# A change to a kernel

A Trainium2 kernel in Tile for eight cores. Each change is traced through the code before it is run; then its result is given, and at the end why.

## The inputs

From the reference program:

~~~python
kernel_name = 'mk_recurrent_d1_jaxref_r8_e1f749'
~~~

The reference program's inputs, by name, type and shape, before any split over the cores:

~~~text
L0_attn_hidden_states: bfloat16 [4, 256, 512]
L0_attn_in_proj_w: bfloat16 [18560, 512]
L0_attn_conv_w: bfloat16 [10240, 1, 4]
L0_attn_conv_b: bfloat16 [10240]
L0_attn_dt_bias: bfloat16 [128]
L0_attn_D: bfloat16 [128]
L0_attn_norm_w: bfloat16 [8192]
L0_attn_out_proj_w: bfloat16 [512, 8192]
L0_ffn_gate_w: bfloat16 [16, 512]
L0_ffn_u: bfloat16 [896, 512]
L0_ffn_g: bfloat16 [896, 512]
L0_ffn_d: bfloat16 [512, 896]
~~~

## The kernel

This version passes the check below.

~~~python
import numpy as np
import concourse.bass as bass
import concourse.tile as tile
from concourse import mybir
BF = mybir.dt.bfloat16
F16 = mybir.dt.float16
F32 = mybir.dt.float32
ACT = mybir.ActivationFunctionType
ALU = mybir.AluOpType
AX = mybir.AxisListType
ENG = mybir.EngineType
PSUM = bass.MemoryType.PSUM
EPS = 1e-5
GROUPS = [list(range(8))]
def input_shard_spec():
    c8 = ("core_a", "core_b", "hbm")
    return {
        "L0_attn_dt_bias": (c8,),
        "L0_attn_D": (c8,),
        "L0_attn_norm_w": (c8,),
        "L0_attn_out_proj_w": (None, c8),
        "L0_ffn_u": (c8, None),
        "L0_ffn_g": (c8, None),
        "L0_ffn_d": (None, c8),
    }
def kernel(tc, ins, outs):
    nc = tc.nc
    out = outs[0]
    X = ins["L0_attn_hidden_states"][:, :, :].rearrange("b s h -> (b s) h")
    W = ins["L0_attn_in_proj_w"]
    CW = ins["L0_attn_conv_w"][:, :, :].rearrange("c o k -> c (o k)")
    CB_ = ins["L0_attn_conv_b"]
    V, S, G, T = nc.vector, nc.scalar, nc.gpsimd, nc.tensor
    import ml_dtypes
    bf = ml_dtypes.bfloat16
    p = np.arange(128)
    NPK = 224 + 32 + 112 + 16 + 40 + 32
    pack = np.zeros((8, 128, NPK), bf)
    for c in range(8):
        pack[c, :, 0:224] = ((np.arange(224)[None, :] - 96) > (p % 32)[:, None]).astype(bf)
        ni = np.zeros((128, 32), np.float32)
        ni[p, p % 32] = -float(2 ** 24)
        pack[c, :, 224:256] = ni.astype(bf)
        for e in range(2):
            pack[c, 2 * c + e, 256 + e * 56:256 + (e + 1) * 56] = 1.0
        d64 = np.zeros((128, 16), np.float16)
        d64[p, p % 16] = 64.0
        pack[c, :, 368:384] = d64.view(bf)
        f = np.zeros((128, 20), np.float32)
        f[:, 0] = -(16 * c + (p % 16) + 1) / 64.0
        f[:, 1] = -(((p // 16) % 2).astype(np.float32))
        f[:, 2:18] = 16 - np.arange(16)
        pack[c, :, 384:424] = f.view(bf)
        pack[c, :, 424:456] = (ni != 0).astype(bf)
    pack_d = nc.inline_tensor(pack.reshape(8 * 128, NPK), name="packc")
    ident_d = nc.inline_tensor(np.eye(128).astype(bf), name="identc")
    from contextlib import ExitStack
    es = ExitStack()
    with es:
        cp = es.enter_context(tc.sbuf_pool(name="const", bufs=1))
        wa = es.enter_context(tc.sbuf_pool(name="worka", bufs=2))
        def sb(shape, dt, name):
            return cp.tile(shape, dt, name=name)
        wk = es.enter_context(tc.sbuf_pool(name="late", bufs=2))
        ees = ExitStack()
        ep = ees.enter_context(tc.sbuf_pool(name="early", bufs=1))
        mm = es.enter_context(tc.tile_pool(name="mm", bufs=2, space=PSUM))
        cy = es.enter_context(tc.tile_pool(name="cy", bufs=2, space=PSUM))
        sgp = es.enter_context(tc.tile_pool(name="sg", bufs=1, space=PSUM))
        rot = [0]
        def etile(shape, dt, name):
            r = rot[0] % 4
            rot[0] += 1
            return sgp.tile(shape, dt, name=name, tag="seg%d" % r)
        man = ExitStack()
        man.enter_context(tc.manual_schedule(engines={ENG.Activation, ENG.PE, ENG.SP, ENG.DVE}))
        def eb(shape, dt, name):
            return ep.tile(shape, dt, name=name)
        wke = ees.enter_context(tc.sbuf_pool(name="earlyw", bufs=2))
        S.preload_act_table_set("natural_log_exp_and_others")
        xt = eb([128, 8, 512], BF, "xt")
        xv = X.rearrange("(t p) h -> p t h", p=128)
        ident = sb([128, 128], BF, "ident")
        nc.sync.dma_start(out=xt[:, 0:2, :], in_=xv[:, 0:2, :])
        S.dma_start(out=ident[:], in_=ident_d[:, :])
        pid = nc.partition_id()
        dn = eb([128, 4, 112], BF, "dn")
        pk = sb([128, NPK], BF, "pk")
        cw = sb([128, 10, 4], BF, "cw")
        rows = eb([18, 128], BF, "rows")
        dtb = sb([128, 1], BF, "dtb")
        Db = sb([128, 16], BF, "Db")
        xo = sb([128, 8, 64], BF, "xo")
        g1 = bass.ds(pid, 1)
        dtT = eb([128, 4, 16], BF, "dtT")
        WT = sb([128, 4, 19 * 128], BF, "WT")
        xrT = eb([128, 4, 1024], BF, "xrT")
        uT = sb([128, 4, 112], BF, "uT")
        gT = sb([128, 4, 112], BF, "gT")
        gwT = sb([128, 4, 16], BF, "gwT")
        WoT = sb([128, 8, 512], BF, "WoT")
        def wload(i, n, r0, gs, r1=0):
            src = W[bass.ds(pid * gs + (r0 + r1), n), :]
            nc.sync.dma_start_transpose(out=WT[:, :, 128 * i:128 * i + n], in_=src)
        nc.sync.dma_start_transpose(out=dtT[:], in_=W[bass.ds(pid * 16 + 18432, 16), :])
        S.dma_start(out=xt[:, 2:4, :], in_=xv[:, 2:4, :])
        S.dma_start(out=xt[:, 4:8, :], in_=xv[:, 4:8, :])
        wload(0, 128, 16384, 128)
        wload(1, 128, 17408, 128)
        wload(2, 256, 8192, 1024)
        wload(4, 256, 8192, 1024, 256)
        wload(6, 512, 8192, 1024, 512)
        wload(10, 512, 0, 1024)
        wload(14, 512, 0, 1024, 512)
        with tc.manual_schedule(engines={ENG.Pool}):
            G.dma_start(out=pk[:], in_=pack_d[bass.ds(pid * 128, 128), :])
            G.dma_start(out=dtb[:], in_=ins["L0_attn_dt_bias"][:].unsqueeze(0).to_broadcast([8, 16]).unsqueeze(2))
            G.dma_start(out=cw[:, 0:2, :], in_=CW[8192:10240, :].rearrange("(t g p) k -> g p t k", t=2, g=8)[g1])
            G.dma_start(out=cw[:, 2:10, :], in_=CW[0:8192, :].rearrange("(g t p) k -> g p t k", g=8, t=8)[g1])
            G.dma_start(out=rows[0:2, :], in_=CB_[8192:10240].rearrange("(t g p) -> g t p", t=2, g=8)[g1])
            G.dma_start(out=rows[2:10, :], in_=CB_[0:8192].rearrange("(g t p) -> g t p", g=8, t=8)[g1])
            G.dma_start(out=rows[10:18, :], in_=ins["L0_attn_norm_w"][:].rearrange("(t p) -> t p", p=128))
            G.dma_start(out=dn[:], in_=ins["L0_ffn_d"][:, :].rearrange("(t p) k -> p t k", p=128))
            G.dma_start(out=Db[:], in_=ins["L0_attn_D"][:].unsqueeze(0).to_broadcast([128, 16]))
        zst = pk[:, 0:224]
        nit = pk[:, 224:256]
        es_t = pk[0:16, 256:368]
        d64t = pk[:, 368:384].bitcast(F16)
        av = pk[:, 384:424].bitcast(F32)
        rank_t = av[:, 2:18]
        eye32 = pk[:, 424:456]
        ones_c = sb([128, 128], BF, "ones_c")
        V.memset(ones_c[:], 1.0)
        mhalf = sb([128, 1], F32, "mhalf")
        V.memset(mhalf[:], -0.5)
        DI = sb([128, 16, 128], BF, "DI")
        wst = sb([128, 4, 10, 32], BF, "wst")
        Ks = sb([128, 4, 2590], BF, "Ks")
        dpool = es.enter_context(tc.tile_pool(name="bounce", bufs=2, space=bass.MemoryType.DRAM))
        xc = sb([128, 8, 256], BF, "xc")
        G.affine_select(out=DI[:], in_=Db[:].unsqueeze(2).to_broadcast([128, 16, 128]),
                        pattern=[[0, 16], [1, 128]], compare_op=ALU.is_equal, fill=0.0, base=0, channel_multiplier=-1)
        G.dma_start(out=xo[:], in_=xv[:, :, bass.ds(pid * 64, 64)])
        Pps = [sb([128, 10, 259], BF, "Pp%d" % z) for z in range(2)]
        for z in range(2):
            V.memset(Pps[z][:, :, 0:3], 0.0)
        xnT = sb([128, 4, 1024], BF, "xnT")
        st6 = sb([128, 8, 6], F32, "st6")
        mv = sb([128, 8, 2], F32, "mv")
        lnr = sb([128, 8], F32, "lnr")
        lnb = sb([128, 8], F32, "lnb")
        def cpy(eng, o, i):
            if eng == "v":
                V.tensor_copy(o, i)
            elif eng == "g":
                G.tensor_copy(o, i)
            else:
                S.copy(o, i)
        def ln_stats(t0, t1):
            for t in range(t0, t1):
                V.bn_stats(out=st6[:, t, :], in_=xt[:, t, :])
            for t in range(t0, t1):
                V.bn_aggr(out=mv[:, t, :], in_=st6[:, t, :])
        def ln_rs(t0, t1):
            n = t1 - t0
            ve = wke.tile([128, 8], F32, name="ve", tag="ve", bufs=3)
            V.tensor_scalar(ve[:, 0:n], mv[:, t0:t1, 1], EPS, None, ALU.add)
            S.activation(ve[:, 0:n], ve[:, 0:n], ACT.Ln)
            S.activation(lnr[:, t0:t1], ve[:, 0:n], ACT.Exp, scale=-0.5)
        def ln_b(t0, t1):
            V.scalar_tensor_tensor(lnb[:, t0:t1], mv[:, t0:t1, 0], -1.0, lnr[:, t0:t1], ALU.mult, ALU.mult)
        his = {}
        def ln_hi(t):
            hi = wke.tile([128, 2, 512], BF, name="hi", tag="hi", bufs=4)
            for j in range(2):
                V.tensor_scalar(hi[:, j, :], xt[:, t + j, :], lnr[:, t + j:t + j + 1], lnb[:, t + j:t + j + 1], ALU.mult, ALU.add)
            his[t] = hi
        def ln_t(t, eng):
            ttrans(his[t][:], xnT, t, eng)
        def ttrans(src, dst, t, eng):
            ps = etile([128, 4, 256], BF, "tp")
            for k in range(4):
                for j in range(2):
                    T.transpose(ps[:, k, 128 * j:128 * j + 128], src[:, j, 128 * k:128 * k + 128], ident[:])
            cpy(eng, dst[:, :, 128 * t:128 * t + 256], ps[:])
        sgs, xtok, bct = {}, {}, {}
        def inproj(b, i0, ps):
            for c in range(2):
                for k in range(4):
                    T.matmul(ps[:, c, :], lhsT=WT[:, k, 128 * (i0 + c):128 * (i0 + c) + 128],
                             rhs=xnT[:, k, 256 * b:256 * b + 256],
                             start=(c == 0 and k == 0), stop=(c == 1 and k == 3), skip_group_check=True)
        def a_in(b, i0, eng="v"):
            ps = mm.tile([128, 2, 256], F32, name="ip", tag="mm")
            inproj(b, i0, ps)
            cpy(eng, Pps[b % 2][:, i0:i0 + 2, 3:259], ps[:])
        bns = {}
        def a_ksw(b, i0, i1):
            n = 259 * (i1 - i0)
            dr = dpool.tile([128, n], BF, name="bn%d" % i0, tag="bn%d" % i0)
            sv = Pps[b % 2][:].rearrange("p i t -> p (i t)")
            nc.sync.dma_start(out=dr[:], in_=sv[:, 259 * i0:259 * i1])
            bns[b, i0] = dr
        def a_ks(b, i0, i1):
            a_ksw(b, i0, i1)
            a_ksr(b, i0, i1)
        def a_ksr(b, i0, i1):
            n = 259 * (i1 - i0)
            dr = bns[b, i0]
            rv = dr[:].rearrange("(g c) n -> c g n", g=4)
            for k in range(4):
                nc.sync.dma_start(out=Ks[32 * k:32 * k + 32, :, 259 * i0:259 * i1 - 3], in_=rv[:, :, k:n - 3 + k])
        def a_conv(b, i0):
            ps = etile([128, 2, 256], F32, "cv")
            for c in range(2):
                for g in range(4):
                    T.matmul(ps[32 * g:32 * g + 32, c, :], lhsT=wst[:, g, i0 + c, :], rhs=Ks[:, g, 259 * (i0 + c):259 * (i0 + c) + 256],
                             start=(c == 0), stop=(c == 1), skip_group_check=True)
            if i0 == 0:
                bct[b] = wa.tile([128, 2, 256], BF, name="bct", tag="bct")
            for c in range(2):
                o = bct[b][:, c, :] if i0 == 0 else xc[:, i0 - 2 + c, :]
                S.activation(o, ps[:, c, :], ACT.Silu, bias=cbf[:, i0 + c:i0 + c + 1])
        def a_xt(b, ch, eng):
            ps = etile([128, 8, 128], BF, "xtp") if b >= 2 else cy.tile([128, 8, 128], BF, name="xtp", tag="cy")
            for i in range(8):
                T.transpose(ps[:, i, :], xc[:, i, 128 * ch:128 * ch + 128], ident[:])
            xtok[b, ch] = wa.tile([128, 1024], BF, name="xtok", tag="xtok%d" % ch)
            cpy(eng, xtok[b, ch][:], ps[:].rearrange("p i c -> p (i c)"))
        def conv_w():
            ps = cy.tile([128, 4, 10], F32, name="cws", tag="cy")
            for k in range(4):
                for g in range(4):
                    T.matmul(ps[32 * k:32 * k + 32, g, :], lhsT=ident[:, 32 * g:32 * g + 32], rhs=cw[:, :, k],
                             start=(g == 0), stop=(g == 3), skip_group_check=True)
            cws = eb([128, 4, 10], BF, "cws")
            V.tensor_copy(cws[:], ps[:])
            G.tensor_tensor(wst[:], cws[:].unsqueeze(3).to_broadcast([128, 4, 10, 32]),
                            eye32.unsqueeze(1).unsqueeze(1).to_broadcast([128, 4, 10, 32]), ALU.mult)
            ps = cy.tile([128, 18], BF, name="rwt", tag="cy")
            T.transpose(ps[:], rows[:], ident[0:18, 0:18])
            V.tensor_copy(cbf[:], ps[:])
        def a_gate(b, i0):
            if i0 == 0:
                sgs[b] = wa.tile([128, 8, 256], BF, name="sgt", tag="sgt")
            ps = mm.tile([128, 2, 256], F32, name="ig", tag="mm")
            inproj(b, 10 + i0, ps)
            S.activation(sgs[b][:, i0:i0 + 2, :], ps[:], ACT.Silu)
        dtr = eb([128, 1024], F32, "dtr")
        dtbf = sb([128, 1], F32, "dtbf")
        csS = sb([128, 1024], F16, "csS")
        vS = sb([128, 1024], F16, "vS")
        def dt_mm(c0, c1):
            ps = mm.tile([128, 512], F32, name="dtp", tag="mm")
            for k in range(4):
                T.matmul(ps[:, 0:c1 - c0], lhsT=WT[:, k, 18 * 128:19 * 128], rhs=xnT[:, k, c0:c1], start=(k == 0), stop=(k == 3))
            S.activation(dtr[:, c0:c1], ps[:, 0:c1 - c0], ACT.Identity, bias=dtbf[:, 0:1])
        t1 = eb([128, 1024], F32, "t1")
        dtc = eb([128, 1024], F32, "dtc")
        hi16 = eb([128, 1024], F16, "hi16")
        def dt_chain_a(c0, c1):
            s = slice(c0, c1)
            S.activation(t1[:, s], dtr[:, s], ACT.Abs)
            S.activation(t1[:, s], t1[:, s], ACT.Exp, scale=-1.0)
            S.activation(t1[:, s], t1[:, s], ACT.Ln, bias=1.0)
        def dt_chain_m(c0, c1):
            s = slice(c0, c1)
            V.scalar_tensor_tensor(dtc[:, s], dtr[:, s], 0.0, t1[:, s], ALU.max, ALU.add)
            V.tensor_scalar(dtc[:, s], dtc[:, s], 0.001, 100.0, ALU.max, ALU.min)
        def dt_chain_m2(c0, c1):
            s = slice(c0, c1)
            S.activation(t1[:, s], dtc[:, s], ACT.Ln)
            V.tensor_scalar(dtr[:, s], dtc[:, s], av[:, 0:1], None, ALU.mult)
        def dt_chain_b(c0, c1, E):
            cs = dtc
            s = slice(c0, c1)
            for z in range(c0, c1, 128):
                V.tensor_tensor_scan(cs[:, z:z + 128], ones_c[:], dtr[:, z:z + 128], 0.0, ALU.mult, ALU.add)
            if E is V:
                V.tensor_copy(hi16[:, s], cs[:, s])
                V.scalar_tensor_tensor(csS[:, s], hi16[:, s], av[:, 1:2], cs[:, s], ALU.mult, ALU.add)
                V.scalar_tensor_tensor(dtr[:, s], t1[:, s], 1.0 / 64.0, cs[:, s], ALU.mult, ALU.subtract)
                V.tensor_copy(hi16[:, s], dtr[:, s])
                V.scalar_tensor_tensor(vS[:, s], hi16[:, s], av[:, 1:2], dtr[:, s], ALU.mult, ALU.add)
            else:
                G.tensor_scalar(t1[:, s], t1[:, s], 1.0 / 64.0, None, ALU.mult)
                G.tensor_scalar(hi16[:, s], cs[:, s], av[:, 1:2], None, ALU.mult)
                G.tensor_tensor(csS[:, s], hi16[:, s], cs[:, s], ALU.add)
                G.tensor_tensor(dtr[:, s], t1[:, s], cs[:, s], ALU.subtract)
                G.tensor_scalar(hi16[:, s], dtr[:, s], av[:, 1:2], None, ALU.mult)
                G.tensor_tensor(vS[:, s], hi16[:, s], dtr[:, s], ALU.add)
        dT = sb([112, 512], BF, "dT")
        def ffn_w():
            ps = etile([112, 4, 128], BF, "td")
            for k in range(4):
                T.transpose(ps[:, k, :], dn[:, k, :], ident[:])
            V.tensor_copy(dT[:].rearrange("p (k f) -> p k f", k=4), ps[:])
        st = {}
        bc = lambda a: a[:].unsqueeze(2).to_broadcast([128, 8, 16])
        rk = rank_t.unsqueeze(1).to_broadcast([128, 8, 16])
        lgs = eb([128, 8, 16], F32, "lgs")
        gsum = eb([128, 16], F32, "gsum")
        wrT = sb([16, 8, 128], BF, "wrT")
        wr = sb([128, 8, 16], BF, "wr")
        def argtop(lt, nm):
            m = sb([128, 8], F32, "m" + nm)
            V.tensor_reduce(m[:], lt[:], AX.X, ALU.max)
            oh = eb([128, 8, 16], F32, "oh" + nm)
            V.tensor_tensor(oh[:], lt[:], bc(m), ALU.is_equal)
            V.tensor_tensor(oh[:], oh[:], rk, ALU.mult)
            k = sb([128, 8], F32, "k" + nm)
            V.tensor_reduce(k[:], oh[:], AX.X, ALU.max)
            V.tensor_tensor(oh[:], oh[:], bc(k), ALU.is_equal)
            return m, oh
        def router_a():
            lg = cy.tile([128, 9, 16], F32, name="lg", tag="cy")
            for k in range(4):
                T.matmul(lg[:, 8, :], lhsT=ones_c[:], rhs=gwT[:, k, :], start=(k == 0), stop=False, skip_group_check=True)
            for t in range(8):
                for k in range(4):
                    T.matmul(lg[:, t, :], lhsT=xrT[:, k, 128 * t:128 * t + 128], rhs=gwT[:, k, :],
                             start=False, stop=(t == 7 and k == 3), skip_group_check=True)
            V.tensor_copy(gsum[:], lg[:, 8, :])
            V.tensor_tensor(lgs[:], mv[:, :, 0].unsqueeze(2).to_broadcast([128, 8, 16]), gsum[:].unsqueeze(1).to_broadcast([128, 8, 16]), ALU.mult)
            V.tensor_tensor(lgs[:], lg[:, 0:8, :], lgs[:], ALU.subtract)
        def router_b():
            V.tensor_tensor(lgs[:], lgs[:], bc(lnr), ALU.mult)
            m1, oh1 = argtop(lgs, "1")
            st["rt"] = m1, oh1
        def router_b1():
            m1, oh1 = st["rt"]
            lg2 = eb([128, 8, 16], F32, "lg2")
            V.scalar_tensor_tensor(lg2[:], oh1[:], -1e30, lgs[:], ALU.mult, ALU.add)
            m2, oh2 = argtop(lg2, "2")
            e2 = sb([128, 8], F32, "e2")
            V.tensor_tensor(e2[:], m1[:], m2[:], ALU.subtract)
            st["rt"] = e2, oh1, oh2
        def router_b2():
            e2, oh1, oh2 = st["rt"]
            S.activation(e2[:], e2[:], ACT.Tanh, scale=0.5)
            w1 = sb([128, 8], F32, "w1")
            V.tensor_scalar(w1[:], e2[:], 0.5, 0.5, ALU.mult, ALU.add)
            V.tensor_scalar(e2[:], e2[:], -0.5, 0.5, ALU.mult, ALU.add)
            V.tensor_tensor(oh1[:], oh1[:], bc(w1), ALU.mult)
            V.tensor_tensor(oh2[:], oh2[:], bc(e2), ALU.mult)
            V.tensor_tensor(wr[:], oh1[:], oh2[:], ALU.add)
        def router_c():
            ps = etile([16, 8, 128], BF, "twr")
            for t in range(8):
                T.transpose(ps[:, t, :], wr[:, t, :], ident[:])
            V.tensor_copy(wrT[:], ps[:])
        cbf = sb([128, 18], F32, "cbf")
        nwf = cbf[:, 10:18]
        def wout():
            G.tensor_tensor(WoT[:], WoT[:], nwf.unsqueeze(2).to_broadcast([128, 8, 512]), ALU.mult)
        fT = sb([112, 1024], BF, "fT")
        def ffn_h1(hf):
            sl = slice(512 * hf, 512 * hf + 512)
            ps = etile([112, 512], F32, "fg")
            for k in range(4):
                T.matmul(ps[:], lhsT=gT[:, k, :], rhs=xnT[:, k, sl], start=(k == 0), stop=(k == 3))
            S.activation(fT[:, sl], ps[:], ACT.Silu)
            ps2 = etile([112, 512], F32, "fu")
            for k in range(4):
                T.matmul(ps2[:], lhsT=uT[:, k, :], rhs=xnT[:, k, sl], start=(k == 0), stop=(k == 3))
            V.tensor_tensor(fT[:, sl], ps2[:], fT[:, sl], ALU.mult)
        def ffn_h2(hf):
            sl = slice(512 * hf, 512 * hf + 512)
            ps3 = etile([112, 512], F32, "fw")
            T.matmul(ps3[:], lhsT=es_t, rhs=wrT[:].rearrange("p a b -> p (a b)")[:, sl], start=True, stop=True)
            V.tensor_tensor(fT[:, sl], ps3[:], fT[:, sl], ALU.mult)
        def ffn_d(t, eng):
            ps = mm.tile([128, 512], F32, name="fd", tag="mm")
            T.matmul(ps[:], lhsT=fT[:, 128 * t:128 * t + 128], rhs=dT[:], start=True, stop=True)
            cpy(eng, fsend[:, :, t, :], ps[:].rearrange("p (s f) -> p s f", s=8))
        def ffn_x():
            with tc.collective(replica_groups=GROUPS, shared_outs=[frecv[:]], sems=1) as cc:
                (recv,) = cc.sems
                inc = cc.remote_dma_broadcast_einops(
                    frecv[:].rearrange("p r t f -> p r (t f)"), fsend[:].rearrange("p r t f -> p r (t f)"),
                    remote_sem=recv, rearrange="R P S F -> S P R F")
                cc.wait_inc(recv, inc, acquire=[frecv[:]])
        def ffn_sum():
            f4 = xp.tile([128, 4, 8, 64], F32, name="f4", tag="fsx")
            G.tensor_tensor(f4[:], frecv[:, 0:4], frecv[:, 4:8], ALU.add)
            G.tensor_tensor(f4[:, 0:2], f4[:, 0:2], f4[:, 2:4], ALU.add)
            G.tensor_tensor(f4[:, 0], f4[:, 0], f4[:, 1], ALU.add)
            st["fs"] = f4
        def ffn_silu():
            S.activation(gg[:], st["fs"][:, 0], ACT.Silu)
        def s_cb(b):
            bc_t = bct[b]
            cbp = cy.tile([128, 2, 128], F32, name="cbp", tag="cy")
            for ch in range(2):
                T.matmul(cbp[:, ch, :], lhsT=bc_t[:, 0, 128 * ch:128 * ch + 128], rhs=bc_t[:, 1, 128 * ch:128 * ch + 128],
                         start=(ch == 0), stop=(ch == 1), skip_group_check=True)
            cbs = wk.tile([128, 2, 128], BF, name="cbs", tag="cbs")
            V.tensor_copy(cbs[:], cbp[:])
            st["cb", b] = cbs
            btp = cy.tile([128, 128], BF, name="btp", tag="cy")
            T.transpose(btp[:], bc_t[:, 0, 0:128], ident[:])
            bt = wk.tile([128, 128], BF, name="bt", tag="bt")
            V.tensor_copy(bt[:], btp[:])
            st["bt", b] = bt
        def s_seg(b, ch, with_v):
            tk = 256 * b + 128 * ch
            if b >= 2:
                nm = ("L%d" if with_v else "Ch%d") % b
                dst = st["pre", nm, ch] if ("pre", nm, ch) in st else xp.tile([128, 16, 128], BF, name=nm, tag="%s_%d" % (nm, ch))
            else:
                dst = wk.tile([128, 16, 128], BF, name="L" if with_v else "Ch", tag="L" if with_v else "Ch", bufs=2 if with_v else 1)
            st["L" if with_v else "Ch", b, ch] = dst
            banks = [sgp.tile([128, 4, 128], F32, name="seg%d" % r, tag="seg%d" % r) for r in range(4)]
            if with_v:
                for r in range(4):
                    T.matmul(banks[r][:], lhsT=vS[32 * r:32 * r + 32, tk:tk + 128],
                             rhs=d64t[32 * r:32 * r + 32, 4 * r:4 * r + 4].unsqueeze(2).to_broadcast([32, 4, 128]),
                             start=True, stop=False, skip_group_check=True)
                for q in range(4):
                    for r in range(4):
                        T.matmul(banks[r][:, :, 32 * q:32 * q + 32], lhsT=zst[32 * r:32 * r + 32, 96 - 32 * q:224 - 32 * q],
                                 rhs=nit[32 * r:32 * r + 32, :].unsqueeze(1).to_broadcast([32, 4, 32]),
                                 start=False, stop=False, skip_group_check=True)
            for hh in range(4):
                for r in range(4):
                    T.matmul(banks[r][:, hh, :],
                             lhsT=d64t[32 * r:32 * r + 32, 4 * r + hh:4 * r + hh + 1].to_broadcast([32, 128]),
                             rhs=csS[32 * r:32 * r + 32, tk:tk + 128],
                             start=(hh == 0 and not with_v), stop=(hh == 3), skip_group_check=True)
            for r in range(4):
                S.activation(dst[:, 4 * r:4 * r + 4, :], banks[r][:], ACT.Exp)
            if with_v and ch == 0 and b != 1:
                st["lw", b] = wk.tile([128, 16], BF, name="lw", tag="lw", bufs=4)
                V.tensor_copy(st["lw", b][:], dst[:, :, 127])
        def s_xs(b):
            if b == 1:
                st["lw", b] = wk.tile([128, 16], BF, name="lw", tag="lw", bufs=4)
                V.tensor_copy(st["lw", b][:], st["L", b, 0][:, :, 127])
            xs = wk.tile([128, 16, 64], BF, name="xs", tag="xs", bufs=1)
            V.tensor_tensor(xs[:], xtok[b, 0][:].rearrange("p (h q) -> p h q", h=16),
                            st["lw", b][:].unsqueeze(2).to_broadcast([128, 16, 64]), ALU.mult)
            st["xs", b] = xs
        def s_state(b):
            prev = wk.tile([128, 1024], BF, name="prev", tag="prev", bufs=1)
            st["prev", b] = prev
            for q in range(2):
                ps = cy.tile([128, 512], F32, name="stp", tag="cy")
                T.matmul(ps[:], lhsT=st["bt", b][:], rhs=st["xs", b][:, 8 * q:8 * q + 8, :].rearrange("p h q -> p (h q)"), start=True, stop=True)
                cpy("s" if b == 1 or (b == 3 and q == 1) else "v", prev[:, 512 * q:512 * q + 512], ps[:])
        def s_lcb(b, ch):
            L = st["L", b, ch]
            V.tensor_tensor(L[:], L[:], st["cb", b][:, ch, :].unsqueeze(1).to_broadcast([128, 16, 128]), ALU.mult)
        def s_di(b, ch, E):
            L = st["L", b, ch]
            E.tensor_tensor(L[:], L[:], DI[:], ALU.add)
        def s_ch(b):
            Ch = st["Ch", b, 1]
            V.tensor_tensor(Ch[:], Ch[:], bct[b][:, 1, 128:256].unsqueeze(1).to_broadcast([128, 16, 128]), ALU.mult)
        def s_y(b, ch, q):
            if q == 0:
                st["yg", b, ch] = wk.tile([128, 8, 128], BF, name="yg", tag="yg%d" % ch)
            yg, xk, L = st["yg", b, ch], xtok[b, ch], st["L", b, ch]
            ps = cy.tile([128, 4, 128], F32, name="yp", tag="cy")
            for i in range(4):
                n = 2 if ch == 0 else 3
                for m in range(1, n):
                    for hb in range(2):
                        h = 8 * q + 2 * i + hb
                        o = ps[64 * hb:64 * hb + 64, i, :]
                        lt = xk[:, 64 * h:64 * h + 64]
                        kw = dict(start=(i == 0 and m == 1), stop=(i == 3 and m == n - 1), skip_group_check=True)
                        if m == 1:
                            T.matmul(o, lhsT=lt, rhs=L[:, h, :], **kw)
                        else:
                            T.matmul(o, lhsT=st["prev", b][:, 64 * h:64 * h + 64], rhs=st["Ch", b, 1][:, h, :], **kw)
            V.tensor_tensor(yg[:, 4 * q:4 * q + 4, :], ps[:], sgs[b][:, 4 * q:4 * q + 4, 128 * ch:128 * ch + 128], ALU.mult)
        def s_sq(b, ch):
            yg = st["yg", b, ch]
            if ch == 0:
                st["rs", b] = wk.tile([128, 2], F32, name="rs", tag="rs")
            sq = wk.tile([128, 8, 128], BF, name="sq", tag="xs" if (b, ch) == (3, 1) else "sq", bufs=1)
            V.tensor_tensor(sq[:], yg[:], yg[:], ALU.mult)
            st["sq", b, ch] = sq
        def s_ss(b, ch):
            ssp = cy.tile([128, 1], F32, name="ssp", tag="cy")
            for i in range(8):
                T.matmul(ssp[:], lhsT=st["sq", b, ch][:, i, :], rhs=ones_c[:, 0:1], start=(i == 0), stop=(i == 7))
            rs = st["rs", b][:, ch:ch + 1]
            V.tensor_scalar(rs, ssp[:], 1.0 / 1024.0, EPS, ALU.mult, ALU.add)
            if b < 3:
                G.tensor_tensor(rs, rs, mhalf[:], ALU.pow)
        def s_rstd(b, sl=slice(0, 2)):
            rs = st["rs", b]
            S.activation(rs[:, sl], rs[:, sl], ACT.Ln)
            S.activation(rs[:, sl], rs[:, sl], ACT.Exp, scale=-0.5)
        def s_send3(ch):
            so = xp.tile([128, 8, 64], BF, name="ssend", tag="ssend3_%d" % ch, bufs=1)
            st["ssend", 3, ch] = so
            opv = st["op", ch]
            rs = st["rs", 3][:, ch:ch + 1]
            S.activation(so[:], opv, ACT.Copy, scale=rs)
        def s_o(b, ch, ev=True):
            op = mm.tile([128, 512], F32, name="op", tag="mm")
            yg = st["yg", b, ch]
            for i in range(8):
                T.matmul(op[:], lhsT=yg[:, i, :], rhs=WoT[:, i, :], start=(i == 0), stop=(i == 7))
            opv = op[:].rearrange("p (s f) -> p s f", s=8)
            if not ev:
                st["op", ch] = opv
                return
            if ch == 0:
                st["ssend", b] = xp.tile([128, 8, 2, 64], BF, name="ssend", tag="ssend%d" % b, bufs=1)
            if b == 2:
                S.activation(st["ssend", b][:, :, ch, :], opv, ACT.Copy, scale=st["rs", b][:, ch:ch + 1])
            else:
                V.tensor_scalar(st["ssend", b][:, :, ch, :], opv, st["rs", b][:, ch:ch + 1], None, ALU.mult)
        OUT = out[:, :, :].rearrange("b s h -> (b s) h")
        def s_x(b, c0=0, n=2):
            rv_t = xp.tile([128, 8, n, 64], BF, name="srecv", tag="srecv%d_%d" % (b, c0), bufs=1)
            with tc.collective(replica_groups=GROUPS, shared_outs=[rv_t[:]], sems=1) as cc:
                (recv,) = cc.sems
                src = st["ssend", b, c0][:] if n == 1 else st["ssend", b][:].rearrange("p r t f -> p r (t f)")
                inc = cc.remote_dma_broadcast_einops(
                    rv_t[:].rearrange("p r t f -> p r (t f)"), src,
                    remote_sem=recv, rearrange="R P S F -> S P R F")
                cc.wait_inc(recv, inc, acquire=[rv_t[:]])
            st["rv", b, c0] = rv_t
        def fin_sum(b, rv_t, og):
            sm = wk.tile([128, 2, 64], F32, name="sm", tag="sm")
            s4 = wk.tile([128, 4, 2, 64], F32, name="s4", tag="s4", bufs=1)
            G.tensor_tensor(s4[:], rv_t[:, 0:4], rv_t[:, 4:8], ALU.add)
            G.tensor_tensor(s4[:, 0:2], s4[:, 0:2], s4[:, 2:4], ALU.add)
            G.tensor_tensor(sm[:], s4[:, 0], s4[:, 1], ALU.add)
            G.tensor_tensor(sm[:], sm[:], gg[:, 2 * b:2 * b + 2, :], ALU.mult)
            G.tensor_tensor(og[:], sm[:], xo[:, 2 * b:2 * b + 2, :], ALU.add)
        def fin(b, c0=0, n=2):
            rv_t = st["rv", b, c0]
            t0 = 2 * b + c0
            og = xp.tile([128, n, 64], BF, name="og", tag="og%d_%d" % (b, c0), bufs=1)
            fin_sum(b, rv_t, og)
            gr = xp.tile([128, 8, n, 64], BF, name="gr", tag="gr%d_%d" % (b, c0), bufs=1)
            with tc.collective(replica_groups=GROUPS, shared_outs=[gr[:]], sems=1) as cc:
                (recv,) = cc.sems
                inc = cc.remote_dma_broadcast_einops(
                    gr[:].rearrange("p r t f -> p r (t f)"), og[:].rearrange("p t f -> p (t f)"),
                    remote_sem=recv, repeat="R P F -> S P R F")
                cc.wait_inc(recv, inc, acquire=[gr[:]])
            st["gr", b, c0] = gr
        def fin_store(b, c0=0, n=2):
            gr = st["gr", b, c0]
            if n == 1:
                r0 = 256 * b + 128 * c0
                nc.sync.dma_start(out=OUT[r0:r0 + 128, :], in_=gr[:].rearrange("p r t f -> p (r t f)"))
                return
            ov = OUT[256 * b:256 * b + 256, :].rearrange("(j p) (r f) -> p r j f", p=128, r=8)
            for j in range(2):
                nc.sync.dma_start(out=ov[:, :, j, :], in_=gr[:, :, j, :])
        ln_stats(0, 2)
        ln_rs(0, 2)
        ln_stats(2, 3)
        ln_b(0, 2)
        ln_hi(0)
        ln_stats(3, 4)
        ln_rs(2, 4)
        ln_t(0, "s")
        V.tensor_copy(WT[:, :, 18 * 128:19 * 128].rearrange("p k (r h) -> p k r h", r=8), dtT[:].unsqueeze(2).to_broadcast([128, 4, 8, 16]))
        G.tensor_copy(dtbf[:], dtb[:])
        dt_mm(0, 256)
        ln_b(2, 4)
        ln_hi(2)
        ln_t(2, "s")
        ln_stats(4, 8)
        dt_chain_a(0, 256)
        ln_rs(4, 8)
        a_in(0, 0)
        dt_chain_m(0, 256)
        dt_chain_m2(0, 256)
        ln_b(4, 8)
        ln_hi(4)
        a_in(0, 2, "s")
        ln_hi(6)
        a_in(0, 4, "s")
        ln_t(4, "s")
        a_ksw(0, 0, 6)
        dt_chain_b(0, 256, V)
        ln_t(6, "s")
        nc.sync.dma_start_transpose(out=gwT[:], in_=ins["L0_ffn_gate_w"][:, :])
        a_in(0, 6, "s")
        a_in(0, 8, "s")
        a_ksw(0, 6, 10)
        a_ksr(0, 0, 6)
        a_ksr(0, 6, 10)
        nc.sync.dma_start_transpose(out=xrT[:], in_=X)
        nc.sync.dma_start_transpose(out=uT[:], in_=ins["L0_ffn_u"][:, :])
        nc.sync.dma_start_transpose(out=gT[:], in_=ins["L0_ffn_g"][:, :])
        nc.sync.dma_start_transpose(out=WoT[:], in_=ins["L0_attn_out_proj_w"][:, :])
        conv_w()
        s_seg(0, 0, True)
        dt_mm(256, 512)
        dt_mm(512, 1024)
        dt_chain_a(256, 1024)
        a_in(1, 0)
        ffn_w()
        s_seg(0, 1, True)
        dt_chain_m(256, 1024)
        dt_chain_m2(256, 1024)
        a_in(1, 2)
        s_seg(0, 1, False)
        a_in(1, 4)
        a_gate(0, 0)
        dt_chain_b(256, 512, G)
        dt_chain_b(512, 1024, G)
        a_conv(0, 0)
        a_gate(0, 2)
        a_conv(0, 2)
        s_ch(0)
        s_cb(0)
        a_in(1, 6)
        a_conv(0, 4)
        a_gate(0, 4)
        a_in(1, 8)
        a_ks(1, 0, 6)
        s_lcb(0, 0)
        s_di(0, 0, G)
        a_gate(0, 6)
        a_conv(0, 6)
        a_in(2, 0)
        a_conv(0, 8)
        a_ks(1, 6, 10)
        s_lcb(0, 1)
        s_di(0, 1, G)
        wout()
        router_a()
        a_gate(1, 0)
        a_xt(0, 0, "v")
        s_xs(0)
        a_xt(0, 1, "s")
        ffn_h1(0)
        s_state(0)
        a_in(2, 2)
        s_y(0, 0, 0)
        ffn_h1(1)
        router_b()
        s_y(0, 0, 1)
        a_gate(1, 2)
        a_conv(1, 0)
        s_sq(0, 0)
        s_y(0, 1, 0)
        router_b1()
        a_gate(1, 4)
        a_conv(1, 2)
        a_conv(1, 4)
        s_y(0, 1, 1)
        s_ss(0, 0)
        s_sq(0, 1)
        router_b2()
        a_in(2, 4)
        a_ksw(2, 0, 6)
        a_conv(1, 6)
        a_gate(1, 6)
        a_conv(1, 8)
        router_c()
        S.preload_act_table_set("natural_log_exp_and_others")
        a_in(2, 6)
        ffn_h2(0)
        ffn_h2(1)
        a_in(2, 8)
        s_ss(0, 1)
        s_seg(1, 0, True)
        a_xt(1, 0, "v")
        s_cb(1)
        a_ksw(2, 6, 10)
        a_ksr(2, 0, 6)
        a_ksr(2, 6, 10)
        a_in(3, 0)
        def h1a():
            s_seg(1, 1, True)
            s_o(0, 0)
            a_in(3, 2)
            s_xs(1)
            s_lcb(1, 0)
            s_di(1, 0, G)
            a_xt(1, 1, "v")
            s_seg(1, 1, False)
            s_lcb(1, 1)
            s_di(1, 1, G)
            s_o(0, 1)
            s_x(0)
            s_state(1)
            s_ch(1)
            s_seg(2, 0, True)
            s_y(1, 0, 0)
            ffn_d(0, "v")
            ffn_d(1, "v")
            s_seg(2, 1, True)
            s_y(1, 0, 1)
            ffn_d(2, "v")
            a_in(3, 4)
            a_ksw(3, 0, 6)
            s_seg(2, 1, False)
            ffn_d(3, "v")
            s_sq(1, 0)
            s_y(1, 1, 0)
            ffn_d(4, "v")
            a_in(3, 6)
            s_seg(3, 0, True)
            s_ss(1, 0)
            ffn_d(5, "v")
            s_y(1, 1, 1)
            a_in(3, 8)
            a_ksw(3, 6, 10)
            s_sq(1, 1)
            ffn_d(6, "v")
            s_seg(3, 1, True)
            ffn_d(7, "v")
            ffn_x()
            s_o(1, 0)
            s_ss(1, 1)
            s_seg(3, 1, False)
        def h2x():
            s_o(1, 1)
            s_x(1)
            a_conv(2, 0)
            a_conv(2, 2)
            a_conv(2, 4)
            a_ksr(3, 0, 6)
            a_gate(2, 0)
            s_ch(2)
            s_cb(2)
            a_gate(2, 2)
            a_conv(2, 6)
            s_lcb(2, 0)
            s_di(2, 0, G)
            ffn_sum()
            a_gate(2, 4)
            a_conv(2, 8)
            a_ksr(3, 6, 10)
            s_lcb(2, 1)
            a_xt(2, 0, "v")
            a_gate(2, 6)
            a_xt(2, 1, "s")
            s_xs(2)
            s_di(2, 1, V)
            a_conv(3, 0)
            s_y(2, 0, 0)
            a_gate(3, 0)
            s_state(2)
            a_conv(3, 2)
            s_y(2, 0, 1)
            a_conv(3, 4)
            s_sq(2, 0)
            s_cb(3)
            a_gate(3, 2)
            s_y(2, 1, 0)
            s_ch(3)
            a_conv(3, 6)
            ffn_silu()
            s_ss(2, 0)
            s_lcb(3, 0)
            a_conv(3, 8)
            s_y(2, 1, 1)
            a_gate(3, 4)
            s_sq(2, 1)
            fin(0)
            fin_store(0)
            fin(1)
            fin_store(1)
            a_xt(3, 0, "s")
        def fb():
            rv2 = xp.tile([128, 8, 2, 64], BF, name="srecv", tag="srecv2", bufs=1)
            gr2 = [xp.tile([128, 512], BF, name="gr", tag="gr2_%d" % c, bufs=1) for c in range(2)]
            og2 = xp.tile([128, 2, 64], BF, name="og", tag="og2", bufs=1)
            rv3 = [xp.tile([128, 8, 64], BF, name="srecv", tag="srecv3_%d" % c, bufs=1) for c in range(2)]
            gr3 = [xp.tile([128, 512], BF, name="gr", tag="gr3_%d" % c, bufs=1) for c in range(2)]
            og3 = [xp.tile([128, 64], BF, name="og", tag="og3_%d" % c, bufs=1) for c in range(2)]
            s_xs(3)
            s_o(2, 0)
            s_ss(2, 1)
            s_lcb(3, 1)
            a_xt(3, 1, "s")
            s_state(3)
            s_o(2, 1)
            s_di(3, 0, V)
            s_di(3, 1, V)
            a_gate(3, 6)
            S.preload_act_table_set("natural_log_exp_and_others")
            s_y(3, 0, 0)
            with tc.collective(replica_groups=GROUPS, shared_outs=[rv2[:], gr2[0][:], gr2[1][:], rv3[0][:], rv3[1][:], gr3[0][:], gr3[1][:]], sems=6) as cc:
                q = cc.sems
                def send_x(dst, src, sem):
                    return cc.remote_dma_broadcast_einops(dst, src, remote_sem=sem, rearrange="R P S F -> S P R F")
                def send_g(dst, src, sem):
                    return cc.remote_dma_broadcast_einops(dst, src, remote_sem=sem, repeat="R P F -> S P R F")
                def tail_sum(c):
                    sm = wk.tile([128, 64], F32, name="sm3", tag="sm3")
                    s4 = wk.tile([128, 4, 64], F32, name="s43", tag="s4", bufs=1)
                    V.tensor_tensor(s4[:], rv3[c][:, 0:4, :], rv3[c][:, 4:8, :], ALU.add)
                    V.tensor_tensor(s4[:, 0:2], s4[:, 0:2], s4[:, 2:4], ALU.add)
                    V.tensor_tensor(sm[:], s4[:, 0], s4[:, 1], ALU.add)
                    V.tensor_tensor(sm[:], sm[:], gg[:, 6 + c, :], ALU.mult)
                    V.tensor_tensor(og3[c][:], sm[:], xo[:, 6 + c, :], ALU.add)
                n = send_x(rv2[:].rearrange("p r t f -> p r (t f)"), st["ssend", 2][:].rearrange("p r t f -> p r (t f)"), q[0])
                cc.wait_inc(q[0], n, acquire=[rv2[:]])
                s_y(3, 0, 1)
                s_y(3, 1, 0)
                s_y(3, 1, 1)
                s_sq(3, 0)
                s_sq(3, 1)
                s_o(3, 0, False)
                s_ss(3, 0)
                s_rstd(3, slice(0, 1))
                s_ss(3, 1)
                s_send3(0)
                s_rstd(3, slice(1, 2))
                fin_sum(2, rv2, og2)
                n = 0
                for t in range(2):
                    n += send_g(gr2[t][:].rearrange("p (r f) -> p r f", r=8), og2[:, t, :], q[1])
                cc.wait_inc(q[1], n, acquire=[gr2[0][:], gr2[1][:]])
                n = send_x(rv3[0][:], st["ssend", 3, 0][:], q[2])
                cc.wait_inc(q[2], n, acquire=[rv3[0][:]])
                s_o(3, 1, False)
                s_send3(1)
                tail_sum(0)
                n = send_x(rv3[1][:], st["ssend", 3, 1][:], q[3])
                n0 = send_g(gr3[0][:].rearrange("p (r f) -> p r f", r=8), og3[0][:], q[4])
                cc.wait_inc(q[3], n, acquire=[rv3[1][:]])
                tail_sum(1)
                n1 = send_g(gr3[1][:].rearrange("p (r f) -> p r f", r=8), og3[1][:], q[5])
                cc.wait_inc(q[4], n0, acquire=[gr3[0][:]])
                cc.wait_inc(q[5], n1, acquire=[gr3[1][:]])
            for j in range(2):
                nc.sync.dma_start(out=OUT[512 + 128 * j:640 + 128 * j, :], in_=gr2[j][:])
            nc.sync.dma_start(out=OUT[768:896, :], in_=gr3[0][:])
            S.dma_start(out=OUT[896:1024, :], in_=gr3[1][:])
        man.close()
        man.enter_context(tc.manual_schedule(engines={ENG.Activation, ENG.PE, ENG.SP}))
        ees.close()
        xp = es.enter_context(tc.sbuf_pool(name="xch", bufs=1, reuse_waits="tile"))
        fsend = xp.tile([128, 8, 8, 64], BF, name="fsend", tag="fsx")
        frecv = xp.tile([128, 8, 8, 64], BF, name="frecv")
        gg = xp.tile([128, 8, 64], F32, name="gg")
        for nm, ch in (("L3", 0), ("L3", 1), ("Ch3", 1), ("Ch2", 1)):
            st["pre", nm, ch] = xp.tile([128, 16, 128], BF, name=nm, tag="%s_%d" % (nm, ch))
        h1a()
        man.close()
        man.enter_context(tc.manual_schedule(engines={ENG.Activation, ENG.PE, ENG.SP, ENG.DVE}))
        h2x()
        man.close()
        with tc.manual_schedule(engines={ENG.Activation, ENG.PE, ENG.SP, ENG.DVE, ENG.Pool}):
            fb()
~~~

## The check

Each version is built for the chip and then run in the instruction-level simulator with its race detector on. The run must end, and the outputs must be finite and agree with the reference within bounds. A version can fail by a data race, a semaphore race, a deadlock, NaN or inf, wrong values, a read of memory that it has not written, or a refusal by the build. The simulator fills memory that was never written with NaN and refuses most reads of bytes that still belong to an earlier tile. Tile gives a tile its slot at its first write; tiles of one tag take their slots in the order in which the code first writes them, while other ready work may be reordered; a deadlock over slots is found when the kernel is built. The race detector takes semaphore waits and drains, with what follows from them, as order. Queue order serves between TensorE's matmuls and transposes, except in the row-tile case below; on another engine it does not order a compute instruction's write after an earlier compute instruction's read, whatever the distance. It also counts as data races, when nothing orders them, two engines on one PSUM bank and 32-partition quadrant, reads included; two matmuls from different row tiles of one tiling mode into one bank and quadrant; and two Pool instructions in which different Q7 cores both read or both write the same 16 partitions, the cores being counted from each operand's start partition. A wait on an engine's compute instruction covers its earlier compute instructions. Most reads of SBUF or PSUM bytes last written under another tensor's name are refused, padding included.

## Change 1, to the kernel above

~~~diff
--- before.py
+++ after.py
@@ -446,7 +446,7 @@
             for q in range(2):
                 ps = cy.tile([128, 512], F32, name="stp", tag="cy")
                 T.matmul(ps[:], lhsT=st["bt", b][:], rhs=st["xs", b][:, 8 * q:8 * q + 8, :].rearrange("p h q -> p (h q)"), start=True, stop=True)
-                cpy("s" if b == 1 or (b == 3 and q == 1) else "v", prev[:, 512 * q:512 * q + 512], ps[:])
+                cpy("s" if b == 3 and q == 1 else "v", prev[:, 512 * q:512 * q + 512], ps[:])
         def s_lcb(b, ch):
             L = st["L", b, ch]
             V.tensor_tensor(L[:], L[:], st["cb", b][:, ch, :].unsqueeze(1).to_broadcast([128, 16, 128]), ALU.mult)
@@ -676,54 +676,54 @@
         def h1a():
             s_seg(1, 1, True)
             s_o(0, 0)
-            a_in(3, 2)
             s_xs(1)
             s_lcb(1, 0)
             s_di(1, 0, G)
+            s_seg(1, 1, False)
+            a_in(3, 2)
             a_xt(1, 1, "v")
-            s_seg(1, 1, False)
+            s_seg(2, 0, True)
             s_lcb(1, 1)
             s_di(1, 1, G)
             s_o(0, 1)
             s_x(0)
+            s_seg(2, 1, True)
             s_state(1)
             s_ch(1)
-            s_seg(2, 0, True)
             s_y(1, 0, 0)
             ffn_d(0, "v")
-            ffn_d(1, "v")
-            s_seg(2, 1, True)
-            s_y(1, 0, 1)
-            ffn_d(2, "v")
             a_in(3, 4)
             a_ksw(3, 0, 6)
             s_seg(2, 1, False)
-            ffn_d(3, "v")
+            s_y(1, 0, 1)
+            ffn_d(1, "v")
+            a_in(3, 6)
             s_sq(1, 0)
             s_y(1, 1, 0)
-            ffn_d(4, "v")
-            a_in(3, 6)
             s_seg(3, 0, True)
-            s_ss(1, 0)
-            ffn_d(5, "v")
-            s_y(1, 1, 1)
+            ffn_d(2, "v")
             a_in(3, 8)
             a_ksw(3, 6, 10)
+            s_y(1, 1, 1)
+            s_ss(1, 0)
+            s_seg(3, 1, True)
+            s_o(1, 0)
             s_sq(1, 1)
+            s_seg(3, 1, False)
+            ffn_d(3, "v")
+            s_o(1, 1)
+            s_ss(1, 1)
+            a_conv(2, 0)
+            ffn_d(4, "v")
+            a_conv(2, 2)
+            ffn_d(5, "v")
+            a_conv(2, 4)
             ffn_d(6, "v")
-            s_seg(3, 1, True)
             ffn_d(7, "v")
+            a_ksr(3, 0, 6)
             ffn_x()
-            s_o(1, 0)
-            s_ss(1, 1)
-            s_seg(3, 1, False)
+            s_x(1)
         def h2x():
-            s_o(1, 1)
-            s_x(1)
-            a_conv(2, 0)
-            a_conv(2, 2)
-            a_conv(2, 4)
-            a_ksr(3, 0, 6)
             a_gate(2, 0)
             s_ch(2)
             s_cb(2)
~~~

### Trace

1. The hunks, in order.
 - `s_state`: for b=1 both halves of `prev` now leave the cy banks through VectorE, not ScalarE.
 - Early `h1a`: `a_in(3, 2)` moves later and `s_seg(1, 1, False)` and `s_seg(2, 0, True)` earlier. Tags mm, seg0..3 and Ch.
 - Middle `h1a`: `s_seg(2, 1, True)` precedes `s_state(1)`; the `ffn_d` calls spread out. Tags mm, cy, sq.
 - Late `h1a`: `s_o(1, 0)`, `s_o(1, 1)`, `s_ss(1, 1)`, three `a_conv(2, ...)`, `a_ksr(3, 0, 6)` and `s_x(1)` now end `h1a`. Tags rs, ssend1, seg, Ks, xc.
 - `h2x` loses the same six calls at its head.

2. Engine legality in `s_state`: `V.tensor_copy` reads one fp32 PSUM bank [128, 512] and writes bf16 SBUF. One PSUM input, 4-byte dtype in PSUM, so legal. The cy tag has two slots, one per q; Tile orders matmul, copy and release.

3. Seg banks. Does the etile rotation change? `h1a` had no etile call, and the first three after it were `a_conv(2, 0)`, `a_conv(2, 2)`, `a_conv(2, 4)`. They remain first and in that order, so the same three tags follow. Each waits for the `Exp` of `s_seg(3, 1, False)`, which precedes it on PE and ScalarE. No cycle.

4. Ch and L. Tag Ch has bufs=1. `Ch(1)` is written by `s_seg(1, 1, False)`; the last readers of `Ch(0)` are `s_y(0, 1, *)`, traced before `h1a`. L of block 1 takes the two slots of block 0, whose last readers `s_y(0, ...)` also precede. For lw the order stays b=0, b=1 (in `s_xs(1)`), 2, 3: four tiles in bufs=4.

5. Pps and the bounce. `a_ksw(3, 0, 6)` reads channel tiles 0..5. `a_in(3, 0)` precedes `h1a`, then `a_in(3, 2)` and `a_in(3, 4)` come before it. `a_ksw(3, 6, 10)` follows `a_in(3, 6)` and `a_in(3, 8)`. All written first.

6. Ks and xc. `a_conv(2, 4)` reads Ks columns up to 259*5+256 = 1551; `a_ksr(3, 0, 6)` overwrites columns 0 to 1551 and is traced after all three convolutions, so Tile adds the wait. `a_conv(2, 2)` and `a_conv(2, 4)` overwrite xc tiles 0..3; the last reader is `a_xt(1, 1, "v")`, earlier in `h1a`. Ordered.

7. sq tag, bufs=1: `s_sq(1, 0)`, then `s_ss(1, 0)`, then `s_sq(1, 1)`, then `s_ss(1, 1)`. Each reader comes before the next writer, so no slot cycle.

8. rs, tile [128, 2] F32, tag rs, bufs=2. The tile for b=1 is made in `s_sq(1, 0)`. `s_ss(1, 0)` writes column 0 by `V.tensor_scalar(rs, ssp[:], 1.0 / 1024.0, EPS, ...)` and the Pool `pow`. `s_o(1, 0)` then reads column 0: written.

9. Who writes column 1 before `s_o(1, 1)`? That call runs `V.tensor_scalar(st["ssend", b][:, :, ch, :], opv, st["rs", b][:, ch:ch + 1], ...)` with ch=1, so it reads rs column 1. The sole writer for b=1 is `s_ss(1, 1)`. The new order is `s_o(1, 1)`, then `s_ss(1, 1)`; before the change `s_ss(1, 1)` ended `h1a` and `s_o(1, 1)` opened `h2x`.

10. Can scheduling repair that? Tile draws dependencies from traced order: the read in `s_o(1, 1)` comes first, and the later write in `s_ss(1, 1)` becomes a write after a read and waits for it. VectorE being free in `h1a` does not help, since that edge fixes the order. The read meets 4 bytes per partition that no instruction wrote as `rs(1)`. In the second slot they were never written; in the slot of `rs(0)` they hold the earlier tile's value. Either case is an unwritten read, certain on every schedule.

11. Downstream: a NaN scale would fill ssend1 at ch=1, and `s_x(1)` and `fin(1)` would carry it to rows 384..511. That follows the bad read.

12. Weighing: slots, banks and bounce order close; the rs column does not. The forecast is a read of memory not written under its tile; NaN spreading from the same read is the alternative form.

Verdict before the run: it reads memory that it has not written, or goes out of bounds (chance of passing: 3 in 100).

### Result

The version read memory that it had not written, or went out of bounds.

~~~text
concourse.bass_interp.WorkerFailure: Worker process crashed during simulation: 2 (exit code 1), 7 (exit code 1), 8 (exit code 1)
Worker 2 raised RuntimeError: Attempt to read data for sbuf tensor rs_1505 (id: 108) accessed memory that's uninitialized
(The other workers' errors are in this exception's `raised`, and on stderr.)
~~~

## Trying a fix

Steps 8 to 10 found this fault: worker 2's refused `rs_1505` (id 108) is, likely, the b=1 tile, whose column 1 `s_o(1, 1)` reads before `s_ss(1, 1)` writes it. The repair must supply that write first; swapping the two calls keeps both in `h1a`. Blocks 0 and 2 already comply.

~~~diff
--- before.py
+++ after.py
@@ -712,6 +712,6 @@
             s_seg(3, 1, False)
             ffn_d(3, "v")
+            s_ss(1, 1)
             s_o(1, 1)
-            s_ss(1, 1)
             a_conv(2, 0)
             ffn_d(4, "v")
~~~

With `s_ss(1, 1)` first, the VectorE write and the Pool `pow` fill column 1, and the scaling in `s_o(1, 1)` waits for both. `s_sq(1, 1)` already precedes, so the `ssp` matmuls have their input, and no tile or byte is added. The remaining risk is a fault that the early stop hid: a slot cycle would already have stopped the build, but a race or a late wrong value among the moved calls could still show. Chance of passing: 88 in 100.

The patched version passed the check.

The run confirms that `s_ss(1, 1)` before `s_o(1, 1)` is enough for the check to pass; the patched version was not run on a chip. It cures the fault and gives up no part of the change but the order of these two calls. No other printed place needs mending: `s_ss(0, 1)` and `s_ss(2, 1)` already precede the `s_o` calls that use their columns. The hidden fault that the forecast allowed for did not show.

## Why change 1 failed

The rule that decides the case is that Tile takes dependencies from traced order, so a first write traced after a read waits behind that read. The rule of the check is that, for most reads, SBUF or PSUM bytes must be written under the tile's own name before they are read.

In the passing kernel, `s_ss(1, 1)` stood in `h1a` and `s_o(1, 1)` opened `h2x`, which protected the read.

The fault is real on a chip too (not run): the program multiplies the block's second half by whatever the slot holds, and the result goes out through `s_x(1)`.

The trace in hindsight. Step 9 decided it, by asking who writes column 1 before `s_o(1, 1)`; step 10 closed it by the dependency direction. The run of the patched version, which only swaps the two calls, confirms the cause.

Recounted: Ks columns 259*5+256 = 1551, four lw tiles in four buffers, rows 384..511 for the second half of block 1, and 4 bytes per partition for one F32 column all hold. One detail of step 9 is false: before the change `s_seg(3, 1, False)`, not `s_ss(1, 1)`, ended `h1a`. The order that the step draws from it, `s_ss(1, 1)` before `s_o(1, 1)`, is right, so the forecast is not touched. Step 1 also miscounts: `h2x` loses six calls, but they are not the same as the eight that the step lists for the end of `h1a`, since `s_o(1, 0)` and `s_ss(1, 1)` stood in `h1a` before.

Step 10 left open whether the slot was fresh or held an older `rs`; the message says uninitialized. Step 11's NaN spread was not reached: the simulator stopped at the read.

To carry over. When calls are reordered in a Tile kernel, check for every part of a tile that is read, a single column of a scalar tile included, that the call writing it is still traced before the first call reading it; Tile orders accesses as traced and will not move the writer ahead.
